# A change to a kernel

A Trainium2 kernel in raw Bass. Each change is traced through the code before it is run; then its result is given, and at the end why.

## The inputs

From the reference program:

~~~python
kernel_name = 'mk_conv_preact_d2_conv_nhwc384_r2_4deea0'
~~~

The reference program's inputs, by name, type and shape:

~~~text
x: float32 [16, 56, 56, 192]
L0_conv_W_attn: float32 [192, 54]
L0_conv_b_attn: float32 [54]
L0_conv_W_v: float32 [192, 192]
L0_conv_b_v: float32 [192]
L0_conv_W_proj: float32 [192, 192]
L0_conv_b_proj: float32 [192]
L1_conv_qkv_weight: float32 [576, 192]
L1_conv_qkv_bias: float32 [576]
L1_conv_proj_weight: float32 [192, 192]
L1_conv_proj_bias: float32 [192]
L1_conv_rel_pos_bias_table: float32 [169, 12]
~~~

## The kernel

This version passes the check below. Parts that the changes do not touch are left out, as marked.

~~~python
from contextlib import ExitStack
import numpy as np
import concourse.bass as bass
from concourse import mybir
F32 = mybir.dt.float32
BF16 = mybir.dt.bfloat16
ALU = mybir.AluOpType
ACT = mybir.ActivationFunctionType
AX = mybir.AxisListType
B, H, W, C = 16, 56, 56, 192
HALF = C // 2
EPS = 1e-5
GROUP = C // 32
OHEADS, KK = 6, 9
LOGITS = OHEADS * KK
LP = 66
HK = LOGITS // 2
SPLITS = 3
ROWS = 8
CHUNKS = H // ROWS
CT = ROWS * W
TT = 112
NT = CT // TT
REPS = 2 * KK
RING = 6
PADD = 6
WS, SHIFT = 7, 3
NH, HD = 12, 16
NW = W // WS
N = WS * WS
RT = NW * N
PAIRS = NW // 2
SLOT = 64
HH = NH // 2
NTAB = 2 * WS - 1
XP = W + SHIFT
ONE = 1
QKV = 8
BDMA = HH * 2
def mixer(nc, x, wa, ba, wv, bv, wp, bp, wqkv, bqkv, wo, bo, table, sel_in, gmat_in, mask_in, out):
    ctx = ExitStack()
    with ctx:
        def sb(name, shape, dt=F32):
            return ctx.enter_context(nc.sbuf_tensor(name, shape, dt))
        def sem(name):
            return ctx.enter_context(nc.semaphore(name))
        ident = sb("ident", [128, 128])
        identb = sb("identb", [128, 128], BF16)
# ... lines 49 to 61 left out
        junk = sb("junk", [128, 512], BF16)
# ... lines 63 to 79 left out
        sex = sb("sex", [TT, NT * LOGITS])
        ssum = sb("ssum", [TT, NT * OHEADS])
        srec = sb("srec", [TT, NT * OHEADS])
        sa = sb("sa", [TT, NT * LOGITS])
        srest = sb("srest", [TT, NT * LOGITS])
        asp = sb("asp", [TT, NT * 2, SPLITS, HK], BF16)
# ... lines 86 to 105 left out
        P = ctx.enter_context(nc.psum_tensor("P", [128, 8, 512], F32))
# ... lines 107 to 121 left out
        s_rec = sem("s_rec"); s_norm = sem("s_norm"); sp_hi = sem("sp_hi"); sp_rest = sem("sp_rest")
        sp_mid = sem("sp_mid"); sp_low = sem("sp_low"); a_turned = sem("a_turned"); a_kept = sem("a_kept")
        rep_mm = sem("rep_mm"); prod_ok = sem("prod_ok"); tail_ok = sem("tail_ok"); padd_ok = sem("padd_ok")
# ... lines 125 to 128 left out
        p_exp = sem("p_exp"); p_sum = sem("p_sum"); p_rec = sem("p_rec"); p_norm = sem("p_norm")
        p_turned = sem("p_turned"); p_kept = sem("p_kept"); y_mm = sem("y_mm"); y_kept = sem("y_kept")
        out_mm = sem("out_mm"); res_kept = sem("res_kept"); out_ok = sem("out_ok")
# ... lines 132 to 140 left out
        def x_load(sp, i, c, slot):
            src = x[bass.ds(i * (H * W) + c * CT, CT), :].rearrange("(t p) n -> p t n", p=TT)
            return sp.dma_start(xin[:, slot, :, :], src)
        NCONST = 20
        @block.sync
        def _(sp):
# ... lines 147 to 174 left out
            with sp.Fori(0, B) as i:
# ... lines 176 to 178 left out
                def spread_k(w, d):
                    R = NW * i + w
                    made = sp.to_reg(ONE + QKV * R + 2)
                    used = sp.to_reg(ONE + 2 * PAIRS * R
                                     + (0 if isinstance(w, int) and w == 0 else 4 * d + 4 - 2 * PAIRS))
                    sp.wait_ge(qkv_kept, made)
                    sp.wait_ge(sc_mm, used)
                    for h in range(2):
                        for m in range(HH):
                            sp.dma_start(kbd[HD * m:HD * m + HD, d, h, m, :],
                                         ks[HD * m:HD * m + HD, h, d * (RT // 2):(d + 1) * (RT // 2)]
                                         ).then_inc(k_in[d], 16)
                def spread_v(w, par):
                    R = NW * i + w
                    made = sp.to_reg(ONE + QKV * (R + 1))
                    used = sp.to_reg(ONE + (PAIRS * NW * i if isinstance(w, int) and w < 2 else PAIRS * (R - 1)))
                    sp.wait_ge(qkv_kept, made)
                    sp.wait_ge(y_mm, used)
                    for s in range(2):
                        for e in range(2):
                            sp.dma_start(vbd[N * e:N * e + N, par, s::2, :],
                                         vs[N * s:N * s + N, :, e, :]).then_inc(v_in, 16)
                def store(w, p):
                    R = NW * i + w
                    sp.wait_ge(out_ok, ONE + PAIRS * R + p + 1)
                    row = WS * w + SHIFT + 2 * p
                    if isinstance(w, int):
                        row %= H
                    n = min(TT, RT - TT * p)
                    sp.dma_start(out[bass.ds(i * (H * W) + row * W, n), :], ot[0:n, p, :]
                                 ).then_inc(out_in[p], 16)
                def row_dmas(w, par, first, last):
                    if not last:
                        spread_k(w + 1, 0)
                    if not first:
                        store(w - 1, 0)
                    if not last:
                        spread_k(w + 1, 1)
                    if not first:
                        for p in range(1, PAIRS):
                            store(w - 1, p)
                    if not last:
                        spread_v(w + 1, 1 - par)
                spread_k(0, 0)
                spread_k(0, 1)
                spread_v(0, 0)
                row_dmas(0, 0, True, False)
                with sp.Fori(0, NW // 2 - 1) as u:
                    row_dmas(2 * u + 1, 1, False, False)
                    row_dmas(2 * u + 2, 0, False, False)
# ... lines 229 to 240 left out
        def _(pe):
# ... lines 242 to 253 left out
            for m in range(2):
                for h in range(2):
                    last = mm(P[0:HALF, 4, m:m + 1], wot[:, h, m * HALF:(m + 1) * HALF], bias[:, 4, h:h + 1],
                              start=(h == 0), stop=(h == 1))
            last.then_inc(bout_mm, 1)
            pe.wait_ge(w_cast, 1)
            def stay_warm(n):
                for _ in range(n):
                    mm(P[:, 7, :], identb[:], junk[:], start=True, stop=True)
            def group_norm(g):
                stay_warm(6)
                pe.wait_ge(g_agg, ONE + 3 * (g + 1))
                mm(P[0:HALF, 6, 0:2], gmat[:], mv[:, :, 0], start=True, stop=True).then_inc(g_mean, 1)
                stay_warm(3)
                pe.wait_ge(g_sq, ONE + g + 1)
                mm(P[0:HALF, 6, 2:4], gmat[:], gsq[:], start=True, stop=True).then_inc(g_var, 1)
                stay_warm(16)
            with pe.Fori(0, B) as i:
# ... lines 272 to 294 left out
                def turn_logits(G):
# ... lines 296 to 300 left out
                    last.then_inc(l_turned, 1)
                def turn_weights(G):
                    pe.wait_ge(sp_low, ONE + G + 1)
                    pe.wait_ge(a_kept, ONE + G)
                    bank = P[0:HK * SPLITS, 4, :].bitcast(BF16)
                    for h in range(2):
                        for t in range(NT):
                            last = turn(bank[:, h * CT + t * TT:h * CT + (t + 1) * TT],
                                        asp[:, 2 * t + h, :, :].rearrange("p s k -> p (s k)"),
                                        identb[0:TT, 0:TT])
                    last.then_inc(a_turned, 1)
                def project(G, c, m, part):
                    if m == 0 and part == 0:
                        pe.wait_ge(padd_ok, ONE + 2 * PADD * (G + 1))
                    if part < 2:
                        mm(P[0:HALF, m, 0:CT], wp_s[:, part, m * HALF:(m + 1) * HALF], y0[:, part, :],
                           start=(part == 0), stop=False)
                    else:
                        mm(P[0:HALF, m, 0:CT], ident[0:HALF, 0:HALF], xa[:, m, bass.ds(c * ROWS, ROWS), 0:W],
                           start=False, stop=True).then_inc(o_mm, 1)
                def outlook(c, first, last_chunk):
                    G = CHUNKS * i + c
                    side = []
                    def prepare_next():
                        return [lambda: (logits(G + 1, 0), logits(G + 1, 1)),
                                lambda: (pe.wait_ge(x1_kept, ONE + (2 * G if first else 2 * G - 2)),
                                         values(G + 1, 0, 0)),
                                lambda: turn_logits(G + 1), lambda: values(G + 1, 0, 1),
                                lambda: values(G + 1, 1, 0), lambda: values(G + 1, 1, 1)]
                    if not last_chunk:
                        side += prepare_next()
                    if not first:
                        for m in range(2):
                            for part in range(3):
                                def step(m=m, part=part):
                                    if part == 0:
                                        if not last_chunk:
                                            pe.wait_ge(v_kept, ONE + 2 * (G + 1) + m + 1)
                                    project(G - 1, c - 1, m, part)
                                side.append(step)
                    side += [None] * (REPS - len(side))
                    if not last_chunk:
                        side[15] = lambda: turn_weights(G + 1)
                    pe.wait_ge(a_kept, ONE + G + 1)
                    par = (c % 2) * 2 * CT
                    for h in range(2):
                        src = at[:, bass.ds(par + h * CT, CT)]
                        for k in range(KK):
                            n = h * KK + k
                            if n >= 3:
                                pe.wait_ge(prod_ok, ONE + REPS * G + n - 2)
                            elif first:
                                pe.wait_ge(prod_ok, ONE + REPS * G)
                            else:
                                pe.wait_ge(prod_ok, ONE + REPS * G + n - 2)
                            mm(P[0:HALF, 5 + n % 3, 0:CT], sel[:, k, :], src, start=True, stop=True
                               ).then_inc(rep_mm, 1)
                            if side[n]:
                                side[n]()
                G0 = CHUNKS * i
                logits(G0, 0)
                logits(G0, 1)
                values(G0, 0, 0)
                turn_logits(G0)
# ... lines 365 to 369 left out
                stay_warm(10)
                pe.wait_ge(v_kept, ONE + 2 * G0 + 2)
                outlook(0, True, False)
                with pe.Fori(1, CHUNKS - 1) as c:
                    outlook(c, False, False)
                outlook(CHUNKS - 1, False, True)
                pe.wait_ge(x1_kept, ONE + 2 * (G0 + CHUNKS - 1))
                for m in range(2):
                    for part in range(3):
                        project(G0 + CHUNKS - 1, CHUNKS - 1, m, part)
                group_norm(2 * i + 1)
                def qkv(w, par, j):
                    R = NW * i + w
                    if j == 0:
                        pe.wait_ge(xw_ok, ONE + 2 * R + 2)
                    if j >= 2:
                        pe.wait_ge(qkv_kept, ONE + QKV * R + j - 1)
                    elif not (isinstance(w, int) and w == 0):
                        pe.wait_ge(qkv_kept, ONE + QKV * R + j - 1)
                    for h in range(2):
                        if j < 4:
                            col = C * (1 - j // 2) + (j % 2) * HALF
                            last = mm(P[0:HALF, j % 2, 0:RT], wt[:, h, col:col + HALF], xw[:, par, h, :],
                                      start=(h == 0), stop=(h == 1))
                        else:
                            p = j - 4
                            last = mm(P[0:2 * N, j % 2, 0:C], xw[:, par, h, p * 2 * N:(p + 1) * 2 * N],
                                      wt[:, h, 2 * C:3 * C], start=(h == 0), stop=(h == 1))
                    last.then_inc(qkv_mm, 1)
                def scores(w, par, p):
                    R = NW * i + w
                    Q = PAIRS * R + p
                    if p % 2 == 0:
                        pe.wait_ge(k_in[p // 2], ONE + 16 * BDMA * (R + 1))
                    if p == 0:
                        pe.wait_ge(qkv_kept, ONE + QKV * R + 4)
                    for h in range(2):
                        if not (isinstance(w, int) and w == 0 and p == 0):
                            pe.wait_ge(t_add, ONE + 2 * Q + h - 1)
                        for s in range(2):
                            win = 2 * p + s
                            col = (win * N) % (RT // 2)
                            last = mm(P[s * SLOT:(s + 1) * SLOT, 2 + h, 0:HH * N],
                                      qs[:, par, h, win * N:win * N + SLOT],
                                      kbd[:, p // 2, h, :, col:col + N], start=True, stop=True)
                        last.then_inc(sc_mm, 1)
                def turn_probs(w, p):
                    Q = PAIRS * (NW * i + w) + p
                    pe.wait_ge(p_norm, ONE + Q + 1)
                    for b in range(2):
                        if not (isinstance(w, int) and w == 0 and p == 0):
                            pe.wait_ge(p_kept, ONE + 2 * Q + b - 1)
                        for c in range(3):
                            hp = 3 * b + c
                            last = turn(P[0:2 * N, 4 + b, c * 128:(c + 1) * 128],
                                        ps_[:, p % 2, hp * 2 * N:(hp + 1) * 2 * N], ident[:])
                        last.then_inc(p_turned, 1)
                def attend(w, par, p):
                    R = NW * i + w
                    Q = PAIRS * R + p
                    if p == 0:
                        pe.wait_ge(v_in, ONE + 64 * (R + 1))
                    pe.wait_ge(p_kept, ONE + 2 * Q + 2)
                    pe.wait_ge(y_kept, ONE + Q)
                    for hp in range(NH // 2):
                        for s in range(2):
                            col = (hp // 3) * 2 * N + s * N
                            r0 = 32 * (hp % 3)
                            last = mm(P[r0:r0 + 32, 6, col:col + N],
                                      vbd[:, par, 2 * p + s, 2 * HD * hp:2 * HD * (hp + 1)],
                                      pt[:, p % 2, hp, s, :], start=True, stop=True)
                    last.then_inc(y_mm, 1)
                def project_out(w, par, p):
                    R = NW * i + w
                    n = min(TT, RT - TT * p)
                    if p == 0:
                        pe.wait_ge(y_kept, ONE + PAIRS * (R + 1))
                        pe.wait_ge(xr_ok, ONE + 2 * (R + 1))
                    pe.wait_ge(out_ok, ONE + PAIRS * R + p)
                    for h in range(2):
                        last = mm(P[0:n, 7, 0:C], yt[:, par, h, p * TT:p * TT + n], wot[:, h, :],
                                  start=(h == 0), stop=(h == 1))
                    for h in range(2):
                        last = turn(P[0:n, 7, C + h * HALF:C + (h + 1) * HALF], xr[:, par, h, p * TT:p * TT + n],
                                    ident[0:HALF, 0:HALF])
                    last.then_inc(out_mm, 1)
                def window_row(w, par, first, last_row):
                    for p in range(PAIRS):
                        turn_probs(w, p)
                        if p < 2:
                            scores(w, par, p + 2)
                        elif not last_row:
                            scores(w + 1, 1 - par, p - 2)
                        if not last_row:
                            qkv(w + 1, 1 - par, 2 * p)
                            qkv(w + 1, 1 - par, 2 * p + 1)
                        attend(w, par, p)
                        if not first:
                            project_out(w - 1, 1 - par, p)
                for j in range(QKV):
                    qkv(0, 0, j)
                scores(0, 0, 0)
                scores(0, 0, 1)
# ... lines 473 to 481 left out
        def _(act):
# ... lines 483 to 493 left out
            def group_norm(g):
                act.wait_ge(g_table, ONE + 2 * g)
                go(table_t[:], eps_s[:], ACT.Sqrt).then_inc(g_table, 1)
                act.wait_ge(g_var, ONE + g + 1)
                go(gstd[:], P[0:HALF, 6, 2:4], ACT.Sqrt, bias=eps_s[:]).then_inc(g_std, 1)
                act.wait_ge(g_table, ONE + 2 * g + 1)
                go(table_t[:], eps_s[:], ACT.Exp).then_inc(g_table, 1)
# ... lines 501 to 503 left out
            with act.Fori(0, B) as i:
# ... lines 505 to 510 left out
                def normalize(G, c):
                    for h in range(2):
                        if h == 0:
                            act.wait_ge(l_mm, ONE + G)
                            act.wait_ge(v_mm, ONE + 2 * G)
                        go(xn[:, h, :].rearrange("p (r n) -> p r n", n=W), xa[:, h, bass.ds(c * ROWS, ROWS), 0:W],
                           ACT.Identity, bias=gb[:, h:h + 1], scale=ga[:, h:h + 1]).then_inc(xn_ok, 1)
# ... lines 518 to 521 left out
                def keep_values(G, c, m):
                    act.wait_ge(v_mm, ONE + 2 * G + m + 1)
                    go(vpad[:, m, bass.ds(c * ROWS + 1, ROWS), 1:W + 1],
                       P[0:HALF, m, 0:CT].rearrange("p (r n) -> p r n", n=W), ACT.Identity,
                       bias=bias[:, 0, m:m + 1]).then_inc(v_kept, 1)
                def exps(G):
                    act.wait_ge(s_sub, ONE + G + 1)
                    act.wait_ge(s_norm, ONE + G)
                    go(sex[:], ssh[:], ACT.Exp).then_inc(s_exp, 1)
                by_half = lambda ap: ap.rearrange("p (n k) -> p n k", k=HK)
                def split_hi(G):
                    act.wait_ge(s_norm, ONE + G + 1)
                    act.wait_ge(a_turned, ONE + G)
                    go(asp[:, :, 0, :], by_half(sa[:]), ACT.Copy).then_inc(sp_hi, 1)
                def split_mid(G):
                    act.wait_ge(sp_rest, ONE + G + 1)
                    go(asp[:, :, 1, :], by_half(srest[:]), ACT.Copy).then_inc(sp_mid, 1)
                def keep_weights(G, c, clamp):
                    act.wait_ge(a_turned, ONE + G + 1)
                    act.wait_ge(rep_mm, ONE + REPS * G if clamp else REPS * (G - 1))
                    go(at[:, bass.ds((c % 2) * 2 * CT, 2 * CT)],
                       P[0:HK * SPLITS, 4, :].bitcast(BF16)[:, 0:2 * CT], ACT.Copy).then_inc(a_kept, 1)
                def keep_x1(G, c):
                    for m in range(2):
                        act.wait_ge(o_mm, ONE + 2 * G + m + 1)
                        go(xa[:, m, bass.ds(c * ROWS, ROWS), 0:W],
                           P[0:HALF, m, 0:CT].rearrange("p (r n) -> p r n", n=W), ACT.Identity,
                           bias=bias[:, 1, m:m + 1]).then_inc(x1_kept, 1)
                def outlook(c, first, last_chunk):
                    G = CHUNKS * i + c
                    if not last_chunk:
                        keep_logits(G + 1)
                        keep_values(G + 1, c + 1, 0)
                        exps(G + 1)
                        keep_values(G + 1, c + 1, 1)
                        if not (isinstance(c, int) and c == CHUNKS - 2):
                            normalize(G + 2, c + 2)
                        split_hi(G + 1)
                        split_mid(G + 1)
                    if not first:
                        keep_x1(G - 1, c - 1)
                    if not last_chunk:
                        keep_weights(G + 1, c + 1, first)
                G0 = CHUNKS * i
                act.wait_ge(g_ready, ONE + 2 * (2 * i + 1))
                normalize(G0, 0)
# ... lines 568 to 588 left out
                def keep_qkv(w, par, j):
                    R = NW * i + w
                    act.wait_ge(qkv_mm, ONE + QKV * R + j + 1)
                    if j == 0:
                        for d in range(2):
                            act.wait_ge(k_in[d], ONE + 16 * BDMA * R)
                    if j == 4:
                        act.wait_ge(v_in, ONE + 64 * R)
                    h = j % 2
                    if j < 2:
                        ins = go(ks[:, h, :], P[0:HALF, h, 0:RT], ACT.Identity, bias=bias[:, 3, h:h + 1])
                    elif j < 4:
                        ins = go(qs[:, par, h, 0:RT], P[0:HALF, h, 0:RT], ACT.Identity, bias=bias[:, 6, h:h + 1])
                    else:
                        dst = vs[:, j - 4, :, :].rearrange("p a (c e d) -> p a c e d", e=2, d=HD)
                        src = P[0:2 * N, h, 0:C].rearrange("p (c e d) -> p c e d", e=2, d=HD)
                        go(dst[:, 0, :, 0, :], src[:, :, 0, :], ACT.Copy)
                        ins = go(dst[:, 1, :, 1, :], src[:, :, 1, :], ACT.Copy)
                    ins.then_inc(qkv_kept, 1)
                def exp_pair(w, p):
                    Q = PAIRS * (NW * i + w) + p
                    act.wait_ge(t_sub, ONE + Q + 1)
                    early = isinstance(w, int) and w == 0 and p < 2
                    act.wait_ge(p_turned, ONE + 2 * Q - 2 * p if early else 2 * Q - 2)
                    go(ps_[:, p % 2, :], ts_[:, p % 2, :], ACT.Exp).then_inc(p_exp, 1)
                def keep_probs(w, p):
                    Q = PAIRS * (NW * i + w) + p
                    for b in range(2):
                        act.wait_ge(p_turned, ONE + 2 * Q + b + 1)
                        if b == 0:
                            early = isinstance(w, int) and w == 0 and p < 2
                            act.wait_ge(y_mm, ONE + Q - p if early else Q - 1)
                        src = P[0:2 * N, 4 + b, 0:384].rearrange("p (c s n) -> p c s n", c=3, s=2)[:, :, :, 0:N]
                        go(pt[:, p % 2, 3 * b:3 * b + 3, :, :], src, ACT.Copy).then_inc(p_kept, 1)
                def keep_residual(w, p):
                    R = NW * i + w
                    n = min(TT, RT - TT * p)
                    act.wait_ge(out_mm, ONE + PAIRS * R + p + 1)
                    act.wait_ge(out_in[p], ONE + 16 * R)
                    go(ot[0:n, p, :], P[0:n, 7, C:2 * C], ACT.Copy).then_inc(res_kept, 1)
                def window_row(w, par, first, last_row):
                    for p in range(PAIRS):
                        keep_probs(w, p)
                        if p < 2:
                            exp_pair(w, p + 2)
                        elif not last_row:
                            exp_pair(w + 1, p - 2)
                        if not last_row:
                            keep_qkv(w + 1, 1 - par, 2 * p)
                            keep_qkv(w + 1, 1 - par, 2 * p + 1)
                        if not first:
                            keep_residual(w - 1, p)
                for j in range(QKV):
                    keep_qkv(0, 0, j)
                exp_pair(0, 0)
                exp_pair(0, 1)
# ... lines 645 to 652 left out
        def _(dve):
# ... lines 654 to 656 left out
            nc.vector.tensor_copy(sel[:].rearrange("p k n -> p (k n)"), self32[:]).then_inc(w_cast, 1)
            ts(bias[:, 6, :], bias[:, 2, :], HD ** -0.5, None, ALU.mult).then_inc(wscaled, 1)
            dve.wait_ge(rel_in, 16 * (1 + 2 * WS))
            for v in range(4):
                tt(relb[:, v, :].rearrange("p (h k) -> p h k", h=NH),
                   rel_raw[:, ::-1, :].rearrange("p k h -> p h k"),
                   mask_s[:, v, :].unsqueeze(1).to_broadcast([128, NH, N]), ALU.add).then_inc(rel_ok, 1)
            dve.wait_ge(bout_mm, 1)
            tt(bout[:], P[0:HALF, 4, 0:2], bias[:, 5, :], ALU.add).then_inc(bout_ok, 1)
            dve.wait_ge(rel_ok, 4)
            dve.wait_ge(bout_ok, 1)
            def group_norm(g, stat, n):
# ... lines 669 to 673 left out
                dve.wait_ge(g_mean, ONE + g + 1)
                tt(gdev[:], mv[:, :, 0], P[0:HALF, 6, 0:2], ALU.subtract).then_inc(g_dev, 1)
                nc.vector.tensor_copy(gmean[:], P[0:HALF, 6, 0:2]).then_inc(g_dev, 1)
                dve.wait_ge(g_dev, ONE + 3 * g + 2)
                tt(gdev[:], gdev[:], gdev[:], ALU.mult).then_inc(g_dev, 1)
                dve.wait_ge(g_dev, ONE + 3 * g + 3)
                tt(gsq[:], gdev[:], mv[:, :, 1], ALU.add).then_inc(g_sq, 1)
                dve.wait_ge(g_std, ONE + g + 1)
                nc.vector.reciprocal(ga[:], gstd[:]).then_inc(g_rstd, 1)
                dve.wait_ge(g_rstd, ONE + g + 1)
                nc.vector.scalar_tensor_tensor(out=gb[:], in0=gmean[:], scalar=-1.0, in1=ga[:],
                                               op0=ALU.mult, op1=ALU.mult).then_inc(g_ready, 2)
            with dve.Fori(0, B) as i:
                for c in range(CHUNKS):
# ... lines 688 to 694 left out
                def soft_shift(G):
                    dve.wait_ge(l_turned, ONE + G + 1)
                    logit = P[0:TT, 3, 0:NT * LP].rearrange("p (t l) -> p t l", t=NT)[:, :, 0:LOGITS].rearrange(
                        "p t (h k) -> p t h k", k=KK)
                    red(by_tile(smx[:]), logit, AX.X, ALU.max).then_inc(s_max, 1)
                    dve.wait_ge(s_max, ONE + G + 1)
                    dve.wait_ge(s_exp, ONE + G)
                    tt(ssh[:].rearrange("p (t h k) -> p t h k", t=NT, k=KK), logit,
                       by_tile(smx[:]).unsqueeze(3).to_broadcast([TT, NT, OHEADS, KK]), ALU.subtract).then_inc(s_sub, 1)
                def soft_sum(G):
                    dve.wait_ge(s_exp, ONE + G + 1)
                    red(ssum[:], by_head(sex[:]), AX.X, ALU.add).then_inc(s_sum, 1)
                    dve.wait_ge(s_sum, ONE + G + 1)
                    dve.wait_ge(s_norm, ONE + G)
                    nc.vector.reciprocal(srec[:], ssum[:]).then_inc(s_rec, 1)
                def stat_x1(G, c):
                    for m in range(2):
# ... lines 712 to 714 left out
                def outlook(c, first, last_chunk):
                    G = CHUNKS * i + c
                    dve.wait_ge(v_kept, ONE + 2 * (G + 1))
                    for h in range(2):
                        for k in range(KK):
                            n = h * KK + k
                            di, dj = k // 3, k % 3
                            dve.wait_ge(rep_mm, ONE + REPS * G + n + 1)
                            if k < RING:
                                dst = prod[:, k, :]
                                if h == 0 and first:
                                    dve.wait_ge(padd_ok, ONE + 2 * PADD * G)
                                else:
                                    dve.wait_ge(padd_ok, ONE + 2 * PADD * G + PADD * (h - 1) + max(k, 1))
                            else:
                                dst = ptail[:, k - RING, :]
                                if k == RING:
                                    dve.wait_ge(padd_ok, ONE + 2 * PADD * G + PADD * h)
                            if di == 2 and dj == 0 and not last_chunk:
                                dve.wait_ge(v_kept, ONE + 2 * (G + 1) + h + 1)
                            tt(dst.rearrange("p (r n) -> p r n", n=W),
                               P[0:HALF, 5 + n % 3, 0:CT].rearrange("p (r n) -> p r n", n=W),
                               vpad[:, h, bass.ds(c * ROWS + di, ROWS), dj:dj + W], ALU.mult).then_inc(prod_ok, 1)
                            if not last_chunk and n == 5:
                                soft_shift(G + 1)
                            if not last_chunk and n == 8:
                                soft_sum(G + 1)
                        dve.wait_ge(prod_ok, ONE + REPS * G + h * KK + KK)
                        tt(ptail[:, 0, :], ptail[:, 0, :], ptail[:, 1, :], ALU.add).then_inc(tail_ok, 1)
                        dve.wait_ge(tail_ok, ONE + 4 * G + 2 * h + 1)
                        tt(ptail[:, 0, :], ptail[:, 0, :], ptail[:, 2, :], ALU.add).then_inc(tail_ok, 1)
                    if not first:
                        stat_x1(G - 1, c - 1)
# ... lines 748 to 754 left out
                stat_x1(G0 + CHUNKS - 1, CHUNKS - 1)
                group_norm(2 * i + 1, x1_stat, 2 * CHUNKS * (i + 1))
                dve.wait_ge(x1_wrap, ONE + 4 * (i + 1))
                dve.wait_ge(g_ready, ONE + 2 * (2 * i + 2))
                def stage_norm(w, par):
                    R = NW * i + w
                    dve.wait_ge(qkv_mm, ONE + QKV * NW * i if isinstance(w, int) and w < 2 else QKV * (R - 1))
                    for h in range(2):
                        rows = xa[:, h, bass.ds(WS * w + SHIFT, WS), SHIFT:XP].rearrange("p r (j c) -> p j r c", c=WS)
                        ts(xw[:, par, h, :].rearrange("p (j r c) -> p j r c", r=WS, c=WS), rows,
                           ga[:, h:h + 1], gb[:, h:h + 1], ALU.mult, ALU.add).then_inc(xw_ok, 1)
                def stage_residual(w, par):
                    R = NW * i + w
                    dve.wait_ge(out_mm, ONE + PAIRS * NW * i if isinstance(w, int) and w < 2 else PAIRS * (R - 1))
                    for h in range(2):
                        ts(xr[:, par, h, :].rearrange("p (r n) -> p r n", n=W),
                           xa[:, h, bass.ds(WS * w + SHIFT, WS), 0:W], bout[:, h:h + 1], None,
                           ALU.add).then_inc(xr_ok, 1)
                def score_max(w, p, bottom):
                    Q = PAIRS * (NW * i + w) + p
                    kind = 2 * bottom + (p == PAIRS - 1)
                    early = isinstance(w, int) and w == 0 and p < 2
                    dve.wait_ge(p_exp, ONE + Q - p if early else Q - 1)
                    for h in range(2):
                        dve.wait_ge(sc_mm, ONE + 2 * Q + h + 1)
                        cols = slice(h * HH * N, (h + 1) * HH * N)
                        tt(ts_[:, p % 2, cols], P[:, 2 + h, 0:HH * N], relb[:, kind, cols], ALU.add).then_inc(t_add, 1)
                    dve.wait_ge(t_add, ONE + 2 * Q + 2)
                    red(mx[:, p % 2, :], ts_[:, p % 2, :].rearrange("p (h k) -> p h k", h=NH), AX.X,
                        ALU.max).then_inc(t_max, 1)
                def prob_sum(w, p):
                    Q = PAIRS * (NW * i + w) + p
                    early = isinstance(w, int) and w == 0 and p < 2
                    dve.wait_ge(p_norm, ONE + Q - p if early else Q - 1)
                    dve.wait_ge(p_exp, ONE + Q + 1)
                    red(sm[:, p % 2, :], ps_[:, p % 2, :].rearrange("p (h k) -> p h k", h=NH), AX.X,
                        ALU.add).then_inc(p_sum, 1)
                    dve.wait_ge(p_sum, ONE + Q + 1)
                    nc.vector.reciprocal(rc[:, p % 2, :], sm[:, p % 2, :]).then_inc(p_rec, 1)
                def keep_y(w, par, p):
                    R = NW * i + w
                    Q = PAIRS * R + p
                    dve.wait_ge(y_mm, ONE + Q + 1)
                    if p == 0:
                        dve.wait_ge(out_mm, ONE + PAIRS * NW * i if isinstance(w, int) and w < 2 else PAIRS * (R - 1))
                    for h in range(2):
                        src = P[0:HALF, 6, h * 2 * N:(h + 1) * 2 * N].rearrange("p (s r c) -> p s r c", s=2, c=WS)
                        dst = yt[:, par, h, :].rearrange("p (r n) -> p r n", n=W)
                        col = SHIFT + 2 * WS * p
                        if p < PAIRS - 1:
                            last = nc.vector.tensor_copy(
                                dst[:, :, col:col + 2 * WS].rearrange("p r (s c) -> p s r c", s=2), src)
                        else:
                            nc.vector.tensor_copy(dst[:, :, col:col + WS], src[:, 0, :, :])
                            nc.vector.tensor_copy(dst[:, :, col + WS:W], src[:, 1, :, 0:WS - SHIFT])
                            last = nc.vector.tensor_copy(dst[:, :, 0:SHIFT], src[:, 1, :, WS - SHIFT:WS])
                    last.then_inc(y_kept, 1)
                def finish(w, p):
                    R = NW * i + w
                    n = min(TT, RT - TT * p)
                    dve.wait_ge(res_kept, ONE + PAIRS * R + p + 1)
                    tt(ot[0:n, p, :], ot[0:n, p, :], P[0:n, 7, 0:C], ALU.add).then_inc(out_ok, 1)
                def window_row(w, par, first, last_row):
                    bottom = last_row
                    for p in range(PAIRS):
                        if p < 2:
                            score_max(w, p + 2, bottom)
                        elif not last_row:
                            score_max(w + 1, p - 2, w == NW - 2 if isinstance(w, int) else False)
                        if p < 3:
                            prob_sum(w, p + 1)
                        elif not last_row:
                            prob_sum(w + 1, 0)
                        keep_y(w, par, p)
                        if not first:
                            finish(w - 1, p)
                        if p == 1:
                            stage_residual(w, par)
                        if p == 3 and not last_row and not (isinstance(w, int) and w == NW - 2):
                            stage_norm(w + 2, par)
# ... lines 835 to 849 left out
        def _(pool):
# ... lines 851 to 854 left out
            pool.wait_ge(idents, 2)
            pool.tensor_copy(identb[:], ident[:]).then_inc(idents, 1)
            for s in counted:
                pool.sem_inc(s, ONE)
# ... lines 859 to 865 left out
            pool.memset(qs[:, 1, :, :], 0.0).then_inc(zeroed, 1)
            pool.memset(junk[:], 0.0).then_inc(idents, 1)
            pool.memset(eps_s[:], EPS).then_inc(zeroed, 1)
            tt = nc.gpsimd.tensor_tensor
            by_head = lambda ap: ap.rearrange("p (n k) -> p n k", k=KK)
            by_half = lambda ap: ap.rearrange("p (n k) -> p n k", k=HK)
            with pool.Fori(0, B) as i:
                def soft_split(G):
                    pool.wait_ge(sp_low, ONE + G)
                    pool.wait_ge(s_rec, ONE + G + 1)
                    tt(by_head(sa[:]), by_head(sex[:]),
                       srec[:].unsqueeze(2).to_broadcast([TT, NT * OHEADS, KK]), ALU.mult).then_inc(s_norm, 1)
                    pool.wait_ge(sp_hi, ONE + G + 1)
                    tt(by_half(srest[:]), by_half(sa[:]), asp[:, :, 0, :], ALU.subtract).then_inc(sp_rest, 1)
                    pool.wait_ge(sp_mid, ONE + G + 1)
                    tt(asp[:, :, 2, :], by_half(srest[:]), asp[:, :, 1, :], ALU.subtract).then_inc(sp_low, 1)
                def outlook(c, last_chunk):
                    G = CHUNKS * i + c
                    for h in range(2):
                        A = 2 * PADD * G + PADD * h
                        D = REPS * G + KK * h
                        pool.wait_ge(padd_ok, ONE + A)
                        pool.wait_ge(prod_ok, ONE + D + 2)
                        tt(psum_p[:], prod[:, 0, :], prod[:, 1, :], ALU.add).then_inc(padd_ok, 1)
                        for k in range(2, RING):
                            pool.wait_ge(prod_ok, ONE + D + k + 1)
                            pool.wait_ge(padd_ok, ONE + A + k - 1)
                            tt(psum_p[:], psum_p[:], prod[:, k, :], ALU.add).then_inc(padd_ok, 1)
                            if h == 0 and k == RING - 1 and not last_chunk:
                                soft_split(G + 1)
                        pool.wait_ge(tail_ok, ONE + 4 * G + 2 * h + 2)
                        pool.wait_ge(padd_ok, ONE + A + PADD - 1)
                        pool.wait_ge(o_mm, ONE + 2 * G)
                        tt(y0[:, h, :], psum_p[:], ptail[:, 0, :], ALU.add).then_inc(padd_ok, 1)
                G0 = CHUNKS * i
                soft_split(G0)
                outlook(0, False)
                with pool.Fori(1, CHUNKS - 1) as c:
                    outlook(c, False)
                outlook(CHUNKS - 1, True)
                per_head = lambda ap: ap.rearrange("p (h k) -> p h k", h=NH)
                spread = lambda ap: ap.unsqueeze(2).to_broadcast([128, NH, N])
                def shift_pair(w, p):
                    Q = PAIRS * (NW * i + w) + p
                    pool.wait_ge(t_max, ONE + Q + 1)
                    tt(per_head(ts_[:, p % 2, :]), per_head(ts_[:, p % 2, :]), spread(mx[:, p % 2, :]),
                       ALU.subtract).then_inc(t_sub, 1)
                def normalize_pair(w, p):
                    Q = PAIRS * (NW * i + w) + p
                    pool.wait_ge(p_rec, ONE + Q + 1)
                    tt(per_head(ps_[:, p % 2, :]), per_head(ps_[:, p % 2, :]), spread(rc[:, p % 2, :]),
                       ALU.mult).then_inc(p_norm, 1)
                def window_row(w, last_row):
                    for p in range(PAIRS):
                        if p < 2:
                            shift_pair(w, p + 2)
                        elif not last_row:
                            shift_pair(w + 1, p - 2)
                        if p < 3:
                            normalize_pair(w, p + 1)
                        elif not last_row:
                            normalize_pair(w + 1, 0)
                shift_pair(0, 0)
                shift_pair(0, 1)
                normalize_pair(0, 0)
                with pool.Fori(0, NW - 1) as w:
                    window_row(w, False)
                window_row(NW - 1, True)
_INS = ["x", "L0_conv_W_attn", "L0_conv_b_attn", "L0_conv_W_v", "L0_conv_b_v", "L0_conv_W_proj",
# ... lines 935 to 956 left out
def kernel(**inputs):
# ... lines 958 to 961 left out
    for name in _INS:
# ... lines 963 to 966 left out
        args.append(nc.dram_tensor(f"in_{name}", a.shape, mybir.dt.from_np(a.dtype), kind="ExternalInput").ap())
    for name, a in _constants().items():
        arrays[f"in_{name}"] = a
        args.append(nc.dram_tensor(f"in_{name}", a.shape, mybir.dt.from_np(a.dtype), kind="ExternalInput").ap())
    args.append(nc.dram_tensor("out", (B * H * W, C), F32, kind="ExternalOutput").ap())
# ... lines 972 to 975 left out
~~~

## The check

Each version is built for the chip and then run in the instruction-level simulator with its race detector on. The run must end, and the outputs must be finite and agree with the reference within bounds. A version can fail by a data race, a semaphore race, a deadlock, NaN or inf, wrong values, a read of memory that it has not written, or a refusal by the build. The simulator fills memory that was never written with NaN and refuses most reads of bytes that still belong to an earlier tile. The race detector takes semaphore waits and drains, with what follows from them, as order. Queue order serves between TensorE's matmuls and transposes, except in the row-tile case below; on another engine it does not order a compute instruction's write after an earlier compute instruction's read, whatever the distance. It also counts as data races, when nothing orders them, two engines on one PSUM bank and 32-partition quadrant, reads included; two matmuls from different row tiles of one tiling mode into one bank and quadrant; and two Pool instructions in which different Q7 cores both read or both write the same 16 partitions, the cores being counted from each operand's start partition. A wait on an engine's compute instruction covers its earlier compute instructions. Most reads of SBUF or PSUM bytes last written under another tensor's name are refused, padding included.

## Change 1, to the kernel above

~~~diff
--- before.py
+++ after.py
@@ -36,6 +36,7 @@
 XP = W + SHIFT
 ONE = 1
 QKV = 8
+STEP_TILES = ((0, 1, 2), (3, 4, 5), (6, 7), ())
 BDMA = HH * 2
 def mixer(nc, x, wa, ba, wv, bv, wp, bp, wqkv, bqkv, wo, bo, table, sel_in, gmat_in, mask_in, out):
     ctx = ExitStack()
@@ -215,10 +216,12 @@
                     if not last:
                         spread_k(w + 1, 1)
                     if not first:
-                        for p in range(1, PAIRS):
-                            store(w - 1, p)
+                        store(w - 1, 1)
                     if not last:
                         spread_v(w + 1, 1 - par)
+                    if not first:
+                        for p in range(2, PAIRS):
+                            store(w - 1, p)
                 spread_k(0, 0)
                 spread_k(0, 1)
                 spread_v(0, 0)
@@ -338,9 +341,11 @@
                                             pe.wait_ge(v_kept, ONE + 2 * (G + 1) + m + 1)
                                     project(G - 1, c - 1, m, part)
                                 side.append(step)
+                    if first or last_chunk:
+                        side += [lambda: stay_warm(2)] * (REPS - 4 - len(side))
                     side += [None] * (REPS - len(side))
                     if not last_chunk:
-                        side[15] = lambda: turn_weights(G + 1)
+                        side[13] = lambda: turn_weights(G + 1)
                     pe.wait_ge(a_kept, ONE + G + 1)
                     par = (c % 2) * 2 * CT
                     for h in range(2):
@@ -461,8 +466,8 @@
                         elif not last_row:
                             scores(w + 1, 1 - par, p - 2)
                         if not last_row:
-                            qkv(w + 1, 1 - par, 2 * p)
-                            qkv(w + 1, 1 - par, 2 * p + 1)
+                            for j in STEP_TILES[p]:
+                                qkv(w + 1, 1 - par, j)
                         attend(w, par, p)
                         if not first:
                             project_out(w - 1, 1 - par, p)
@@ -538,7 +543,7 @@
                     go(asp[:, :, 1, :], by_half(srest[:]), ACT.Copy).then_inc(sp_mid, 1)
                 def keep_weights(G, c, clamp):
                     act.wait_ge(a_turned, ONE + G + 1)
-                    act.wait_ge(rep_mm, ONE + REPS * G if clamp else REPS * (G - 1))
+                    act.wait_ge(rep_mm, ONE + (REPS * G if clamp else REPS * (G - 1)))
                     go(at[:, bass.ds((c % 2) * 2 * CT, 2 * CT)],
                        P[0:HK * SPLITS, 4, :].bitcast(BF16)[:, 0:2 * CT], ACT.Copy).then_inc(a_kept, 1)
                 def keep_x1(G, c):
@@ -554,10 +559,10 @@
                         keep_values(G + 1, c + 1, 0)
                         exps(G + 1)
                         keep_values(G + 1, c + 1, 1)
+                        split_hi(G + 1)
+                        split_mid(G + 1)
                         if not (isinstance(c, int) and c == CHUNKS - 2):
                             normalize(G + 2, c + 2)
-                        split_hi(G + 1)
-                        split_mid(G + 1)
                     if not first:
                         keep_x1(G - 1, c - 1)
                     if not last_chunk:
@@ -609,7 +614,7 @@
                     Q = PAIRS * (NW * i + w) + p
                     act.wait_ge(t_sub, ONE + Q + 1)
                     early = isinstance(w, int) and w == 0 and p < 2
-                    act.wait_ge(p_turned, ONE + 2 * Q - 2 * p if early else 2 * Q - 2)
+                    act.wait_ge(p_turned, ONE + (2 * Q - 2 * p if early else 2 * Q - 2))
                     go(ps_[:, p % 2, :], ts_[:, p % 2, :], ACT.Exp).then_inc(p_exp, 1)
                 def keep_probs(w, p):
                     Q = PAIRS * (NW * i + w) + p
@@ -617,7 +622,7 @@
                         act.wait_ge(p_turned, ONE + 2 * Q + b + 1)
                         if b == 0:
                             early = isinstance(w, int) and w == 0 and p < 2
-                            act.wait_ge(y_mm, ONE + Q - p if early else Q - 1)
+                            act.wait_ge(y_mm, ONE + (Q - p if early else Q - 1))
                         src = P[0:2 * N, 4 + b, 0:384].rearrange("p (c s n) -> p c s n", c=3, s=2)[:, :, :, 0:N]
                         go(pt[:, p % 2, 3 * b:3 * b + 3, :, :], src, ACT.Copy).then_inc(p_kept, 1)
                 def keep_residual(w, p):
@@ -629,13 +634,13 @@
                 def window_row(w, par, first, last_row):
                     for p in range(PAIRS):
                         keep_probs(w, p)
+                        if not last_row:
+                            for j in STEP_TILES[p]:
+                                keep_qkv(w + 1, 1 - par, j)
                         if p < 2:
                             exp_pair(w, p + 2)
                         elif not last_row:
                             exp_pair(w + 1, p - 2)
-                        if not last_row:
-                            keep_qkv(w + 1, 1 - par, 2 * p)
-                            keep_qkv(w + 1, 1 - par, 2 * p + 1)
                         if not first:
                             keep_residual(w - 1, p)
                 for j in range(QKV):
@@ -735,9 +740,9 @@
                             tt(dst.rearrange("p (r n) -> p r n", n=W),
                                P[0:HALF, 5 + n % 3, 0:CT].rearrange("p (r n) -> p r n", n=W),
                                vpad[:, h, bass.ds(c * ROWS + di, ROWS), dj:dj + W], ALU.mult).then_inc(prod_ok, 1)
-                            if not last_chunk and n == 5:
+                            if not last_chunk and n == 3:
                                 soft_shift(G + 1)
-                            if not last_chunk and n == 8:
+                            if not last_chunk and n == 6:
                                 soft_sum(G + 1)
                         dve.wait_ge(prod_ok, ONE + REPS * G + h * KK + KK)
                         tt(ptail[:, 0, :], ptail[:, 0, :], ptail[:, 1, :], ALU.add).then_inc(tail_ok, 1)
@@ -758,14 +763,14 @@
                 dve.wait_ge(g_ready, ONE + 2 * (2 * i + 2))
                 def stage_norm(w, par):
                     R = NW * i + w
-                    dve.wait_ge(qkv_mm, ONE + QKV * NW * i if isinstance(w, int) and w < 2 else QKV * (R - 1))
+                    dve.wait_ge(qkv_mm, ONE + (QKV * NW * i if isinstance(w, int) and w < 2 else QKV * (R - 1)))
                     for h in range(2):
                         rows = xa[:, h, bass.ds(WS * w + SHIFT, WS), SHIFT:XP].rearrange("p r (j c) -> p j r c", c=WS)
                         ts(xw[:, par, h, :].rearrange("p (j r c) -> p j r c", r=WS, c=WS), rows,
                            ga[:, h:h + 1], gb[:, h:h + 1], ALU.mult, ALU.add).then_inc(xw_ok, 1)
                 def stage_residual(w, par):
                     R = NW * i + w
-                    dve.wait_ge(out_mm, ONE + PAIRS * NW * i if isinstance(w, int) and w < 2 else PAIRS * (R - 1))
+                    dve.wait_ge(out_mm, ONE + (PAIRS * NW * i if isinstance(w, int) and w < 2 else PAIRS * (R - 1)))
                     for h in range(2):
                         ts(xr[:, par, h, :].rearrange("p (r n) -> p r n", n=W),
                            xa[:, h, bass.ds(WS * w + SHIFT, WS), 0:W], bout[:, h:h + 1], None,
@@ -774,7 +779,7 @@
                     Q = PAIRS * (NW * i + w) + p
                     kind = 2 * bottom + (p == PAIRS - 1)
                     early = isinstance(w, int) and w == 0 and p < 2
-                    dve.wait_ge(p_exp, ONE + Q - p if early else Q - 1)
+                    dve.wait_ge(p_exp, ONE + (Q - p if early else Q - 1))
                     for h in range(2):
                         dve.wait_ge(sc_mm, ONE + 2 * Q + h + 1)
                         cols = slice(h * HH * N, (h + 1) * HH * N)
@@ -785,7 +790,7 @@
                 def prob_sum(w, p):
                     Q = PAIRS * (NW * i + w) + p
                     early = isinstance(w, int) and w == 0 and p < 2
-                    dve.wait_ge(p_norm, ONE + Q - p if early else Q - 1)
+                    dve.wait_ge(p_norm, ONE + (Q - p if early else Q - 1))
                     dve.wait_ge(p_exp, ONE + Q + 1)
                     red(sm[:, p % 2, :], ps_[:, p % 2, :].rearrange("p (h k) -> p h k", h=NH), AX.X,
                         ALU.add).then_inc(p_sum, 1)
@@ -796,7 +801,7 @@
                     Q = PAIRS * R + p
                     dve.wait_ge(y_mm, ONE + Q + 1)
                     if p == 0:
-                        dve.wait_ge(out_mm, ONE + PAIRS * NW * i if isinstance(w, int) and w < 2 else PAIRS * (R - 1))
+                        dve.wait_ge(out_mm, ONE + (PAIRS * NW * i if isinstance(w, int) and w < 2 else PAIRS * (R - 1)))
                     for h in range(2):
                         src = P[0:HALF, 6, h * 2 * N:(h + 1) * 2 * N].rearrange("p (s r c) -> p s r c", s=2, c=WS)
                         dst = yt[:, par, h, :].rearrange("p (r n) -> p r n", n=W)
@@ -817,14 +822,14 @@
                 def window_row(w, par, first, last_row):
                     bottom = last_row
                     for p in range(PAIRS):
+                        if p < 3:
+                            prob_sum(w, p + 1)
+                        elif not last_row:
+                            prob_sum(w + 1, 0)
                         if p < 2:
                             score_max(w, p + 2, bottom)
                         elif not last_row:
                             score_max(w + 1, p - 2, w == NW - 2 if isinstance(w, int) else False)
-                        if p < 3:
-                            prob_sum(w, p + 1)
-                        elif not last_row:
-                            prob_sum(w + 1, 0)
                         keep_y(w, par, p)
                         if not first:
                             finish(w - 1, p)
@@ -870,15 +875,18 @@
             by_head = lambda ap: ap.rearrange("p (n k) -> p n k", k=KK)
             by_half = lambda ap: ap.rearrange("p (n k) -> p n k", k=HK)
             with pool.Fori(0, B) as i:
-                def soft_split(G):
-                    pool.wait_ge(sp_low, ONE + G)
-                    pool.wait_ge(s_rec, ONE + G + 1)
-                    tt(by_head(sa[:]), by_head(sex[:]),
-                       srec[:].unsqueeze(2).to_broadcast([TT, NT * OHEADS, KK]), ALU.mult).then_inc(s_norm, 1)
-                    pool.wait_ge(sp_hi, ONE + G + 1)
-                    tt(by_half(srest[:]), by_half(sa[:]), asp[:, :, 0, :], ALU.subtract).then_inc(sp_rest, 1)
-                    pool.wait_ge(sp_mid, ONE + G + 1)
-                    tt(asp[:, :, 2, :], by_half(srest[:]), asp[:, :, 1, :], ALU.subtract).then_inc(sp_low, 1)
+                def soft_split(G, step):
+                    if step == 0:
+                        pool.wait_ge(sp_low, ONE + G)
+                        pool.wait_ge(s_rec, ONE + G + 1)
+                        tt(by_head(sa[:]), by_head(sex[:]),
+                           srec[:].unsqueeze(2).to_broadcast([TT, NT * OHEADS, KK]), ALU.mult).then_inc(s_norm, 1)
+                    elif step == 1:
+                        pool.wait_ge(sp_hi, ONE + G + 1)
+                        tt(by_half(srest[:]), by_half(sa[:]), asp[:, :, 0, :], ALU.subtract).then_inc(sp_rest, 1)
+                    else:
+                        pool.wait_ge(sp_mid, ONE + G + 1)
+                        tt(asp[:, :, 2, :], by_half(srest[:]), asp[:, :, 1, :], ALU.subtract).then_inc(sp_low, 1)
                 def outlook(c, last_chunk):
                     G = CHUNKS * i + c
                     for h in range(2):
@@ -891,14 +899,15 @@
                             pool.wait_ge(prod_ok, ONE + D + k + 1)
                             pool.wait_ge(padd_ok, ONE + A + k - 1)
                             tt(psum_p[:], psum_p[:], prod[:, k, :], ALU.add).then_inc(padd_ok, 1)
-                            if h == 0 and k == RING - 1 and not last_chunk:
-                                soft_split(G + 1)
+                            if h == 0 and k >= RING - 3 and not last_chunk:
+                                soft_split(G + 1, k - (RING - 3))
                         pool.wait_ge(tail_ok, ONE + 4 * G + 2 * h + 2)
                         pool.wait_ge(padd_ok, ONE + A + PADD - 1)
                         pool.wait_ge(o_mm, ONE + 2 * G)
                         tt(y0[:, h, :], psum_p[:], ptail[:, 0, :], ALU.add).then_inc(padd_ok, 1)
                 G0 = CHUNKS * i
-                soft_split(G0)
+                for step in range(3):
+                    soft_split(G0, step)
                 outlook(0, False)
                 with pool.Fori(1, CHUNKS - 1) as c:
                     outlook(c, False)
@@ -917,14 +926,14 @@
                        ALU.mult).then_inc(p_norm, 1)
                 def window_row(w, last_row):
                     for p in range(PAIRS):
+                        if p < 3:
+                            normalize_pair(w, p + 1)
+                        elif not last_row:
+                            normalize_pair(w + 1, 0)
                         if p < 2:
                             shift_pair(w, p + 2)
                         elif not last_row:
                             shift_pair(w + 1, p - 2)
-                        if p < 3:
-                            normalize_pair(w, p + 1)
-                        elif not last_row:
-                            normalize_pair(w + 1, 0)
                 shift_pair(0, 0)
                 shift_pair(0, 1)
                 normalize_pair(0, 0)
~~~

### Trace

1. Hunks in order.
 - `STEP_TILES`: new tuple giving the qkv tiles per pair.
 - SP `row_dmas`: `spread_v(w + 1)` moves ahead of the stores for p=2,3 (vbd, vs, ot, `v_in`, `out_in`).
 - PE `outlook`: `stay_warm(2)` fills the spare side slots of the first and last chunk (bank 7); `turn_weights` moves from slot 15 to 13 (bank 4, `sp_low`).
 - PE `window_row`: qkv tiles 3/3/2/0 per pair (banks 0, 1).
 - ACT: parentheses in the waits of `keep_weights`, `exp_pair` and `keep_probs`; `normalize` moves after `split_mid`; `keep_qkv` goes before `exp_pair`, by `STEP_TILES`.
 - DVE: `soft_shift` at n=3, `soft_sum` at n=6; parentheses in the waits of `stage_norm`, `stage_residual`, `score_max`, `prob_sum` and `keep_y`; `prob_sum` before `score_max`.
 - Pool: `soft_split` cut into three steps after k=3,4,5; `normalize_pair` before `shift_pair`.

2. Parentheses. `ONE + A if cond else B` parsed as `(ONE + A) if cond else B`, so the else branch lacked ONE. The new waits are stricter by one. Can any of them never be met?
 - `exp_pair`: `ONE + 2Q-2` is exactly the turns of pairs up to Q-2, the last reader of `ps_[:, p % 2]`.
 - `keep_probs`: `Q-1` means attend up to Q-2.
 - `score_max` and `prob_sum`: `Q-1` means pairs up to Q-2.
 - `stage_norm(w+2)`: `QKV*(R-1)` with R=w+2 means row w's qkv, issued during row w-1.
 - `stage_residual` and `keep_y`: `PAIRS*(R-1)` means the projections of row w-2, issued during row w-1.
 - `keep_weights(G+1)` in the middle: `REPS*G` means the replications of chunk G-1, the last reader of that `at` half.
 
 All are produced earlier in every queue.

3. SP order. `spread_v(w+1)` waits for `qkv_kept` at all eight tiles of row w+1 (step 2 of row w) and `y_mm` through row w-1. Before it stand `store(w-1,0)` and `store(w-1,1)`, from `finish` in steps 0 and 1 of row w. The stores for p=2,3 now follow. `keep_residual(w,p)` needs them only in row w+1. No cycle.

4. Window tiles. In step 0 the PE runs qkv 0,1,2. Tile 2 reuses bank 0 and waits `qkv_kept >= ONE + QKV*R + 1`, that is, tile 0 kept. ACT keeps tile 0 in its step 0 after `keep_probs(w,0)`, whose `p_turned` comes from `turn_probs(w,0)`, earlier on the PE. Step 1: `keep_qkv` j=4 waits `v_in >= ONE + 64*R` with R=w+1, so row w's spread, which SP issued in `row_dmas(w-1)`. `scores(w+1,0)` in step 2 needs `qkv_kept` +4, and tile 3 is kept in step 1. The earlier write of `qs[:, 1-par]` follows scores of row w-1, because the awaited `qkv_mm` comes from a later matmul and matmuls complete in program order. Closed.

5. DVE, Pool and ACT pair order. `prob_sum(Q+1)` needs `p_exp` of Q+1, made in ACT step p-1. `normalize_pair(Q+1)` needs that `prob_sum`, now first on DVE. `shift_pair(Q+2)` needs `score_max(Q+2)`, which needs `scores(Q+2)` of PE step p; those scores need only `t_add` of Q+1. `exp_pair` behind `keep_qkv` does not block the PE, since the qkv matmuls wait on `qkv_kept` alone. Consistent.

6. Softmax moves. Pool step 0 after k=3 waits `s_rec`, made by DVE after product 6. Products 0 to 8 of h=0 wait only on the previous chunk's `padd_ok`, so DVE reaches n=6 without current Pool work. `exps(G+1)` needs `s_sub` (DVE n=3) and `l_turned` (PE slot 2). Pool steps 1 and 2 need `split_hi` and `split_mid`, now ahead of `normalize`. PE at n=13 needs products 0 to 10; product 10 (h=1, k=1) needs `padd_ok` at 1, already made. `turn_weights` then finds `sp_low` reachable. `asp` is rewritten after `a_turned`. The bodies of `values`, `turn_logits` and `keep_logits` are partly left out; no printed line suggests a cycle.

7. Side slots with `stay_warm`. For the first chunk, `prepare_next()` gives 6 entries and no project steps, so `REPS - 4 - len(side)` = 18-4-6 = 8 entries fill slots 6 to 13. Slot 13 is then overwritten by `turn_weights`, leaving `stay_warm(2)` in slots 6 to 12. For the last chunk there are 6 project steps, then warm matmuls in slots 6 to 13. Operand check: `identb` and `junk` are bf16 SBUF tensors, already used by `stay_warm(6)`; legal.

8. Which bank does it write? `mm(P[:, 7, :], identb[:], junk[:], start=True, stop=True)` writes all 128 partitions and 512 columns of bank 7. The replications write `P[0:HALF, 5 + n % 3, 0:CT]`, so n = 2, 5, 8, 11, 14, 17 use bank 7. DVE reads that same bank in `tt(dst..., P[0:HALF, 5 + n % 3, 0:CT]..., ALU.mult).then_inc(prod_ok, 1)`. Is the DVE read finished before each warm matmul?
 - Slot 6: rep 6 waits `prod_ok >= ONE + REPS*G + 4`, products 0 to 3. Product 5, which reads bank 7 from rep 5, is not covered. Warm matmuls go at once with no wait of their own.
 - Slot 7: rep 7 waits for products 0 to 4; product 5 is still not covered.
 - Slot 8: rep 8 writes bank 7 and raises `rep_mm`, then two warm matmuls overwrite bank 7 directly behind it. DVE waits only `rep_mm >= ONE + REPS*G + 9`, met by rep 8 itself.

9. Does another wait order product 5 before slot 6? Slots 0 to 5 wait on x1 and logits keeps, and none of the printed ones counts a product past 3. In the other direction, product 5 waits only for `rep_mm` of n=5. So a PE write and a DVE read of bank 7, partitions 0 to 95, are unordered. The Trainium skill's PSUM page states that a TensorE write and a VectorE read on one bank and quadrant at the same time raise a collision error, and nothing arbitrates. Slot 8 would further put zeros (`junk` is memset to 0.0) in place of the replicated weights.

10. Could the old uses of `stay_warm` have been safe for another reason? They stand in `group_norm`, at the start, before `outlook(0, ...)` and before the first `window_row`, outside the replication loop, where bank 7 holds no pending replication of the same chunk. The new slots lie inside it. Nothing in the diff moves the warm bank or the ring of three.

11. Weighing. Reordering and stricter waits trace through without a cycle. The warm matmuls in slots 6 to 12 of the very first chunk of batch 0 hit bank 7 while products 5, 8 and 11 are unprotected. The lack of order holds on every schedule, and it is met in the first `outlook`, before any output comparison; wrong values would be the consequence. The forecast is a data race on PSUM bank 7.

Verdict before the run: it fails with a data race (chance of passing: 3 in 100).

### Result

The version failed with a data race.

~~~text
PsumBankConflict: PSUM bank conflict (core 0): DVE READ(P) and the earlier PE WRITE(P) both use PSUM bank 7, partitions 0-31, and nothing orders them: the earlier instruction is PE instruction #178 and engine DVE is only synchronized with PE instructions through #174.
Prior Instruction I-985 :  PE Matmult out=[dt.float32@P_set+3584:[[4096, 128], [1, 512]]] in=[dt.bfloat16@junk_set:[[512, 128], [1, 512]], dt.bfloat16@identb_set:[[128, 128], [1, 128]]] start_tensor_calc=True stop_tensor_calc=True tile_size=(128, 128) tile_position=(0, 0) 
Current Instruction I-3650 : DVE TensorTensor wait:S[padd_ok]>=R[DVE_tmp_3617] out=[dt.float32@prod_set+2240:[[2688, 96], [1, 448]]] in=[dt.float32@P_set+3584:[[4096, 96], [1, 448]], dt.float32@vpad_set+60:[[6728, 96], [58, 8], [1, 56]]] op=AluOpType.mult  update:S[prod_ok]++1
~~~

## Trying a fix

Step 8 found this: the message's bank 7, PE instruction #178 and `prod` slot 5 (offset 2240) are its slot-6 warm matmul against product 5. Warm-ups need the bank the next replication overwrites, under that replication's `prod_ok` wait; this also mends slots 8 and 11.

~~~diff
--- before.py
+++ after.py
@@ -261,7 +261,7 @@
             last.then_inc(bout_mm, 1)
             pe.wait_ge(w_cast, 1)
-            def stay_warm(n):
+            def stay_warm(n, bank=7):
                 for _ in range(n):
-                    mm(P[:, 7, :], identb[:], junk[:], start=True, stop=True)
+                    mm(P[:, bank, :], identb[:], junk[:], start=True, stop=True)
             def group_norm(g):
                 stay_warm(6)
@@ -343,5 +343,8 @@
                                 side.append(step)
                     if first or last_chunk:
-                        side += [lambda: stay_warm(2)] * (REPS - 4 - len(side))
+                        def warm_next(n):
+                            pe.wait_ge(prod_ok, ONE + REPS * G + n - 1)
+                            stay_warm(2, 5 + (n + 1) % 3)
+                        side += [lambda n=n: warm_next(n) for n in range(len(side), REPS - 4)]
                     side += [None] * (REPS - len(side))
                     if not last_chunk:
~~~

In slot n the wait counts products 0 to n-2, so the last reader of bank `5 + (n + 1) % 3` has finished. Replication n+1 makes the same wait and overwrites the zeros before its own product reads, so no new cycle or wrong value follows. PE queue order covers the two writes. The remaining risk is a fault of the moved softmax or window steps that the first message hid; their printed waits trace through. Chance of passing: 86 in 100.

The patched version passed the check.

The run confirms that waiting for product n-2 and then warming bank `5 + (n + 1) % 3` clears the race; the patched version was not run on a chip. This cures the fault and keeps the fillers, but a filler no longer runs while the PE waits for that product. The message does not name slot 6, but its numbers fit: if #174 is replication 5, for which product 5 waits, slot 7's first filler comes at least five PE instructions later. The reorderings were tested only together.

## Why change 1 failed

The deciding rule comes from the check and from the Trainium skill's PSUM page: two engines that touch one bank and quadrant, even for reading, need an order between them.

Before the change, the only printed matmuls in the replication loop that wrote banks 5 to 7 were the replications. From n=3, `ONE + REPS * G + n - 2` made each of them wait for product n-3, the last reader of its bank.

A chip is harmed too: the PSUM page says that such an overlap raises a collision error and spoils reads.

The trace in hindsight. Step 8 decided it, and step 9 confirmed it; the counts for slots 6, 7 and 8 recount correctly.

False words:
- Step 5, "those scores need only `t_add`": `scores` also waits on `k_in[p // 2]` for even p, and on `qkv_kept` at p=0.
- Step 5, "wait on `qkv_kept` alone": j=0 also waits on `xw_ok`.
- Step 6, "wait only on the previous chunk's `padd_ok`": every product waits on `rep_mm`, and product 6 also on `v_kept`.
- Step 9, "product 5 waits only for `rep_mm` of n=5": it also waits on `padd_ok`, as the message's DVE instruction shows; that counts Pool adds and does not order it against the warm matmul.

Step 10's "at the start" has no printed call. It omits what protects the `group_norm` call printed after the last chunk: `project` waits on `padd_ok`, behind `tail_ok` and all products. Steps 6, 9 and 10 rest partly on left-out lines.

The patched version keeps every reordering, so the deadlock doubts of steps 2 to 6 are settled for the simulator.

To carry over. When a matmul is added to a loop that rotates PSUM banks, even one whose result nobody reads, check that every other engine's access to its bank and quadrants is ordered against it, and that it overwrites no result still to be read.
